# Step counter that paces the background work (units, delayed adds) beside the dense pipeline

A Trainium2 kernel in Tile, reviewed for correctness before it was run.

## The reference

~~~python
import numpy as np
import jax
import jax.numpy as jnp
def _softmax(x, axis=-1):
    return jax.nn.softmax(x, axis=axis)
def _gelu(x):
    return jax.nn.gelu(x, approximate=True)
def _silu(x):
    return jax.nn.silu(x)
def _sigmoid(x):
    return jax.nn.sigmoid(x)
def _layernorm(x, axis=-1, eps=1e-05):
    m = jnp.mean(x, axis=axis, keepdims=True)
    v = jnp.var(x, axis=axis, keepdims=True)
    return (x - m) / jnp.sqrt(v + eps)
def _scatter_add(tgt, idx, src, axis=0):
    return tgt.at[idx].add(src)
def _segment_sum(src, seg, n):
    return jax.ops.segment_sum(src, seg, n)
kernel_name = 'mk_macaron_d1_jaxref_r8_b4f904'
def setup_inputs(seed: int=0):
    np.random.seed(seed)
    _w = jnp.asarray
    def _L0_attn_setup():
        import jax, jax.numpy as jnp
        import numpy as np
        B_, T_, D_ = (8, 512, 128)
        def _reference_tuple_inner(u, WA, WB, WAf, WBf, w1, w2, b, Wc):
            bsz, seq_len, _ = u.shape
            xf = jnp.concatenate([u[:, :1], jnp.einsum('btd,ed->bte', u[:, 1:], WB)], axis=1)
            xb = jnp.concatenate([jnp.einsum('btd,ed->bte', u[:, 1:], WBf), u[:, -1:]], axis=1)
            gamma = jax.nn.sigmoid(xf @ w1.T + xb @ w2.T + b)
            y = gamma * (xf + xb) + (1.0 - gamma) * u
            final_output = jax.nn.sigmoid(y @ Wc.T).reshape(bsz, seq_len)
            return (y, gamma, final_output)
        key = jax.random.key(seed)
        ks = jax.random.split(key, 9)
        s = 1.0 / np.sqrt(D_)
        return {'u': jax.random.normal(ks[0], (B_, T_, D_), dtype=jnp.float32), 'WA': jax.random.uniform(ks[1], (D_, D_), jnp.float32, -s, s), 'WB': jax.random.uniform(ks[2], (D_, D_), jnp.float32, -s, s), 'WAf': jax.random.uniform(ks[3], (D_, D_), jnp.float32, -s, s), 'WBf': jax.random.uniform(ks[4], (D_, D_), jnp.float32, -s, s), 'w1': jax.random.uniform(ks[5], (1, D_), jnp.float32, -s, s), 'w2': jax.random.uniform(ks[6], (1, D_), jnp.float32, -s, s), 'b': jnp.zeros((1,), dtype=jnp.float32), 'Wc': jax.random.uniform(ks[7], (1, D_), jnp.float32, -s, s)}
    _L0_attn_in = _L0_attn_setup()
    def _L0_ffn_setup():
        import jax, jax.numpy as jnp
        import numpy as np
        TOP_K = 8
        key = jax.random.key(seed)
        ks = jax.random.split(key, 6)
        B, S, D, F, E = (2, 128, 128, 64, 64)
        x = jax.random.normal(ks[0], (B, S, D), dtype=jnp.float32)
        centroids = jax.random.normal(ks[1], (E, D), dtype=jnp.float32) * 0.05
        expert_biases = jnp.zeros((E,), dtype=jnp.float32)
        Ws_up = jax.random.normal(ks[2], (D, F), dtype=jnp.float32) / np.sqrt(D)
        Ws_down = jax.random.normal(ks[3], (F, D), dtype=jnp.float32) / np.sqrt(F)
        W_up = jax.random.normal(ks[4], (E, D, F), dtype=jnp.float32) / np.sqrt(D)
        W_down = jax.random.normal(ks[5], (E, F, D), dtype=jnp.float32) / np.sqrt(F)
        return {'x': x, 'centroids': centroids, 'expert_biases': expert_biases, 'Ws_up': Ws_up, 'Ws_down': Ws_down, 'W_up': W_up, 'W_down': W_down}
    _L0_ffn_in = _L0_ffn_setup()
    _d = {'L0_attn_u': _L0_attn_in['u'], 'L0_attn_WA': _L0_attn_in['WA'], 'L0_attn_WB': _L0_attn_in['WB'], 'L0_attn_WAf': _L0_attn_in['WAf'], 'L0_attn_WBf': _L0_attn_in['WBf'], 'L0_attn_w1': _L0_attn_in['w1'], 'L0_attn_w2': _L0_attn_in['w2'], 'L0_attn_b': _L0_attn_in['b'], 'L0_attn_Wc': _L0_attn_in['Wc'], 'L0_ffn_centroids': _L0_ffn_in['centroids'], 'L0_ffn_expert_biases': _L0_ffn_in['expert_biases'], 'L0_ffn_Ws_up': _L0_ffn_in['Ws_up'], 'L0_ffn_Ws_down': _L0_ffn_in['Ws_down'], 'L0_ffn_W_up': _L0_ffn_in['W_up'], 'L0_ffn_W_down': _L0_ffn_in['W_down']}
    _x0 = _d['L0_attn_u']
    _d['L0_attn_u'] = jax.random.normal(jax.random.fold_in(jax.random.key(seed), 1), (8, 512, 128), dtype=_x0.dtype)
    del _x0
    return _d
def reference(L0_attn_u, L0_attn_WA, L0_attn_WB, L0_attn_WAf, L0_attn_WBf, L0_attn_w1, L0_attn_w2, L0_attn_b, L0_attn_Wc, L0_ffn_centroids, L0_ffn_expert_biases, L0_ffn_Ws_up, L0_ffn_Ws_down, L0_ffn_W_up, L0_ffn_W_down):
    def _L0_attn_ref(u, WA, WB, WAf, WBf, w1, w2, b, Wc):
        import jax, jax.numpy as jnp
        import numpy as np
        B_, T_, D_ = (8, 512, 128)
        def _reference_tuple_inner(u, WA, WB, WAf, WBf, w1, w2, b, Wc):
            bsz, seq_len, _ = u.shape
            xf = jnp.concatenate([u[:, :1], jnp.einsum('btd,ed->bte', u[:, 1:], WB)], axis=1)
            xb = jnp.concatenate([jnp.einsum('btd,ed->bte', u[:, 1:], WBf), u[:, -1:]], axis=1)
            gamma = jax.nn.sigmoid(xf @ w1.T + xb @ w2.T + b)
            y = gamma * (xf + xb) + (1.0 - gamma) * u
            final_output = jax.nn.sigmoid(y @ Wc.T).reshape(bsz, seq_len)
            return (y, gamma, final_output)
        return _reference_tuple_inner(u, WA, WB, WAf, WBf, w1, w2, b, Wc)[0]
    def _L0_ffn_ref(x, centroids, expert_biases, Ws_up, Ws_down, W_up, W_down):
        import jax, jax.numpy as jnp
        import numpy as np
        TOP_K = 8
        B, S, D = x.shape
        E = centroids.shape[0]
        T = B * S
        xf = x.reshape(T, D)
        shared = jax.nn.silu(xf @ Ws_up) @ Ws_down
        aff = xf @ centroids.T
        biased = aff + expert_biases
        _, idx = jax.lax.top_k(biased, TOP_K)
        sel = jnp.take_along_axis(aff, idx, axis=1)
        w = jax.nn.sigmoid(sel)
        w = w / (jnp.sum(w, axis=-1, keepdims=True) + 1e-08)
        cw = jnp.zeros((T, E), dtype=x.dtype).at[jnp.arange(T)[:, None], idx].add(w)
        h = jax.nn.silu(jnp.einsum('td,edf->etf', xf, W_up))
        y = jnp.einsum('etf,efd->etd', h, W_down)
        routed = jnp.einsum('etd,te->td', y, cw)
        return (shared + routed).reshape(B, S, D)
    x = L0_attn_u
    x = x + 0.5 * _L0_ffn_ref(_layernorm(x, axis=-1), L0_ffn_centroids, L0_ffn_expert_biases, L0_ffn_Ws_up, L0_ffn_Ws_down, L0_ffn_W_up, L0_ffn_W_down)
    x = x + _L0_attn_ref(_layernorm(x, axis=-1), L0_attn_WA, L0_attn_WB, L0_attn_WAf, L0_attn_WBf, L0_attn_w1, L0_attn_w2, L0_attn_b, L0_attn_Wc)
    x = x + 0.5 * _L0_ffn_ref(_layernorm(x, axis=-1), L0_ffn_centroids, L0_ffn_expert_biases, L0_ffn_Ws_up, L0_ffn_Ws_down, L0_ffn_W_up, L0_ffn_W_down)
    return x
_drawn_inputs = setup_inputs
def setup_inputs(seed=0):
    import zlib
    import numpy as np
    out = dict(_drawn_inputs(seed))
    spreads = {'L0_ffn_expert_biases': (0.0, 0.1)}
    factors = {}
    for name, (base, spread) in spreads.items():
        noise = np.random.default_rng([zlib.crc32(name.encode()), seed]).standard_normal(out[name].shape)
        drawn = base * np.exp(spread * noise) if base else spread * noise
        out[name] = jnp.asarray(drawn.astype(out[name].dtype))
    for name, factor in factors.items():
        out[name] = (out[name] * factor).astype(out[name].dtype)
    return out
~~~

## The kernel before

This version deadlocked:

~~~text
DeadlockException: Deadlock detected!
Tile back_7163 (needed by I-7168, InstDMACopy from kernel.py::687) is waiting for a slot of tag 'back' (without tag= or offset=, a tile's tag is its name) of pool 'back' (bufs=6); all of that tag's slots are held by back_7102, back_7108, back_7115, back_7122, back_7129, back_7157.
Tile cw147_7276 (needed by I-7277, InstDMACopy from kernel.py::303) is waiting for a slot of tag 'cw' of pool 'cwp' (bufs=6); all of that tag's slots are held by cw141_6945, cw142_6981, cw143_7013, cw144_7140, cw145_7197, cw146_7233.
If the tiles on a line above must be live at the same time, raise bufs= for their tag or give some of them another tag.
  line 873, in kernel: with _tile.TileContext(nc) as tc:
~~~

~~~python
from collections import deque
from contextlib import ExitStack
import concourse.bass as bass
import concourse.tile as tile
from concourse import mybir
from concourse.bass_types import dram_disjoint_views
from concourse.masks import make_identity
from concourse._compat import with_exitstack
F32 = mybir.dt.float32
I32 = mybir.dt.int32
AF = mybir.ActivationFunctionType
ALU = mybir.AluOpType
AX = mybir.AxisListType
P = 128
EPS_LN = 1e-5
EPS_W = 1e-8
LOWEST = -3.4028234663852886e38
GROUP = 2
SCALE_LAG = 12
DOWN_LAG = 14
CW_BUFS = 6
FIRST = 11
SHARED = (16, 24)
HID_BUFS = DOWN_LAG + 2
CHUNKS = [(0, (5, 6, 7))]
DENSE = [(0, s) for s in range(5)] + [(1, s) for s in range(8)]
LATER_X = (5, 2, 6, 7, 3, 4)
CHUNK_DELAY = 6
QUAD = 4
UNIT_LAG = 4
UNIT_PERIOD = 3
POOL_RATE = 1.25
BACK_BUFS = 6
ADD_LAG = 4
@with_exitstack
def macaron_kernel(
    ctx: ExitStack,
    tc: tile.TileContext,
    x: bass.AP,
    wb: bass.AP,
    wbf: bass.AP,
    w1: bass.AP,
    w2: bass.AP,
    b: bass.AP,
    centroids: bass.AP,
    expert_biases: bass.AP,
    ws_up: bass.AP,
    ws_down: bass.AP,
    w_up: bass.AP,
    w_down: bass.AP,
    out: bass.AP,
):
    nc = tc.nc
    B, T, D = x.shape
    E, _, F = w_up.shape
    NT = T // P
    NP = E // 2
    NG = NP // GROUP
    D1 = D + 1
    K = 8
    H = T // 2
    NH = NT // 2
    assert D == P and 2 * F == P and E == F and NT == 4 and NP % GROUP == 0
    const = ctx.enter_context(tc.tile_pool(name="const", bufs=1))
    resid = ctx.enter_context(tc.tile_pool(name="resid", bufs=1))
    norm = ctx.enter_context(tc.tile_pool(name="norm", bufs=2))
    route = ctx.enter_context(tc.tile_pool(name="route", bufs=2))
    small = ctx.enter_context(tc.tile_pool(name="small", bufs=4))
    cwp = ctx.enter_context(tc.tile_pool(name="cwp", bufs=CW_BUFS))
    hid = ctx.enter_context(tc.tile_pool(name="hid", bufs=HID_BUFS))
    unit = ctx.enter_context(tc.tile_pool(name="unit", bufs=2))
    chunk = ctx.enter_context(tc.tile_pool(name="chunk", bufs=1))
    back = ctx.enter_context(tc.tile_pool(name="back", bufs=BACK_BUFS))
    dram = ctx.enter_context(tc.tile_pool(name="dram", bufs=2, space=bass.MemoryType.DRAM))
    ps_up = ctx.enter_context(tc.tile_pool(name="ps_up", bufs=2, space=bass.MemoryType.PSUM))
    ps_y = ctx.enter_context(tc.tile_pool(name="ps_y", bufs=2, space=bass.MemoryType.PSUM))
    ps_m = ctx.enter_context(tc.tile_pool(name="ps_m", bufs=1, space=bass.MemoryType.PSUM))
    ps_un = ctx.enter_context(tc.tile_pool(name="ps_un", bufs=2, space=bass.MemoryType.PSUM))
    ctx.enter_context(tc.manual_schedule())
    xs = [
        resid.tile([P, NT, D], F32, tag=f"x{s}", name=f"x{s}") for s in range(B)
    ]
    ident = const.tile([P, P], F32, name="ident")
    make_identity(nc, ident)
    minus_half = const.tile([P, NT], F32, name="minus_half")
    nc.gpsimd.memset(minus_half, -0.5)
    warm = const.tile([P, 1], F32, name="warm")
    nc.scalar.activation(warm, ident[:, 0:1], AF.Silu)
    def load_x(s, a=0, e=NT):
        src = x[s].rearrange("(n p) d -> p n d", p=P)
        nc.sync.dma_start(out=xs[s][:, a:e, :], in_=src[:, a:e, :])
    wup = const.tile([P, E, F], F32, name="wup")
    wdn = const.tile([P, E, D], F32, name="wdn")
    wsl = const.tile([P, 2, 2, F], F32, name="wsl")
    wsdn = const.tile([P, D], F32, name="wsdn")
    cent = const.tile([E, D], F32, name="cent")
    bias_bc = const.tile([P, E], F32, name="bias_bc")
    wb_sb = const.tile([D, D], F32, name="wb_sb")
    wbf_sb = const.tile([D, D], F32, name="wbf_sb")
    w12 = const.tile([P, 2, D], F32, name="w12")
    w12c = const.tile([D, 2], F32, name="w12c")
    b_bc = const.tile([P, 1], F32, name="b_bc")
    def load_up(e0, e1):
        nc.sync.dma_start(
            out=wup[:, e0:e1, :], in_=w_up[e0:e1].rearrange("e d f -> d e f")
        )
    def load_down(e0, e1, odd):
        dst = wdn.rearrange("f (q two) d -> two f q d", two=2)[odd]
        src = w_down[e0:e1].rearrange("(q two) f d -> two f q d", two=2)
        for k in range(2):
            nc.sync.dma_start(
                out=dst[k * F : (k + 1) * F, e0 // 2 : e1 // 2, :], in_=src[k ^ odd]
            )
    load_x(0, 0, NH)
    load_x(0, NH, NT)
    nc.sync.dma_start(out=cent, in_=centroids)
    for k in range(2):
        nc.sync.dma_start(out=wsl[:, k, k, :], in_=ws_up)
    load_up(0, E // 8)
    nc.sync.dma_start(out=bias_bc, in_=expert_biases.partition_broadcast(P))
    load_up(E // 8, E // 4)
    load_up(E // 4, E // 2)
    load_up(E // 2, E)
    load_x(1)
    load_down(0, E // 2, 0)
    def load_rest():
        for k in range(2):
            nc.sync.dma_start(out=wsdn[k * F : (k + 1) * F, :], in_=ws_down)
        yield
        load_down(E // 2, E, 0)
        yield
        yield
        for s in LATER_X[:2]:
            load_x(s)
            yield
        nc.sync.dma_start(out=wb_sb, in_=wb)
        nc.sync.dma_start(out=wbf_sb, in_=wbf)
        nc.sync.dma_start(out=w12[:, 0, :], in_=w1[0].partition_broadcast(P))
        nc.sync.dma_start(out=w12[:, 1, :], in_=w2[0].partition_broadcast(P))
        with nc.allow_non_contiguous_dma(reason="two columns, once"):
            nc.sync.dma_start(out=w12c[:, 0:1], in_=w1.rearrange("o d -> d o"))
            nc.sync.dma_start(out=w12c[:, 1:2], in_=w2.rearrange("o d -> d o"))
        nc.sync.dma_start(out=b_bc, in_=b.partition_broadcast(P))
        yield
        for s in LATER_X[2:]:
            load_x(s)
            yield
            yield
        for e in range(0, E, E // 8):
            load_down(e, e + E // 8, 1)
            yield
            yield
    def transposed(dst, src, rows):
        ps = ps_un.tile([P, 512], F32, tag="un", name="turn_ps")
        nc.tensor.transpose(ps[:, :rows], src, ident[:rows, :rows])
        nc.scalar.copy(dst, ps[:, :rows])
    turn_ps = ps_un.tile([P, 512], F32, tag="un", name="cent_ps")
    nc.tensor.transpose(turn_ps[:, :E], cent, ident[:E, :E])
    for k in range(2):
        nc.scalar.copy(wsl[:, k, 1 - k, :], turn_ps[:, :E])
    mix_b = const.tile([P, D1], F32, name="mix_b")
    mix_bf = const.tile([P, D1], F32, name="mix_bf")
    half_b = const.tile([P, 1], F32, name="half_b")
    def make_mix():
        for k, (dst, src) in enumerate(((mix_b, wb_sb), (mix_bf, wbf_sb))):
            transposed(dst[:, :D], src, D)
            ps = ps_un.tile([P, 512], F32, tag="un", name="gate_ps")
            nc.tensor.matmul(
                ps[:, 0:1], lhsT=src, rhs=w12c[:, k : k + 1], start=True, stop=True
            )
            nc.scalar.copy(dst[:, D:D1], ps[:, 0:1])
            yield
        nc.scalar.mul(half_b, b_bc, 0.5)
    G4 = max(len(seqs) for _, seqs in CHUNKS) * NT
    UNITS = G4 * P * K // P + E
    ones = const.tile([P, P], F32, name="ones")
    nc.gpsimd.memset(ones, 1.0)
    below = const.tile([P, P], F32, name="below")
    nc.gpsimd.memset(below, 0.0)
    nc.gpsimd.affine_select(
        out=below,
        in_=below,
        compare_op=ALU.is_ge,
        fill=1.0,
        base=0,
        pattern=[[-1, P]],
        channel_multiplier=1,
    )
    upto = const.tile([E, E], F32, name="upto")
    nc.gpsimd.tensor_tensor(upto, below[:E, :E], ident[:E, :E], ALU.add)
    count = const.tile([E, UNITS], F32, name="count")
    nc.gpsimd.iota(
        count,
        pattern=[[1, UNITS]],
        base=0,
        channel_multiplier=0,
        allow_small_or_imprecise_dtypes=True,
    )
    first_row = const.tile([E, UNITS], F32, name="first_row")
    nc.gpsimd.tensor_scalar(first_row, count, float(P), None, ALU.mult)
    zeros = const.tile([P, D], F32, name="zeros")
    nc.gpsimd.memset(zeros, 0.0)
    def stats(src, name, parts=1):
        st = small.tile([P, NT, nc.vector.BN_STATS_DIM], F32, tag="st", name=f"st_{name}")
        mv = small.tile([P, NT, nc.vector.BN_AGGR_DIM], F32, tag="mv", name=f"mv_{name}")
        rstd = small.tile([P, NT], F32, tag="rstd", name=f"rstd_{name}")
        for part in range(parts):
            js = range(part * NT // parts, (part + 1) * NT // parts)
            for j in js:
                nc.vector.bn_stats(st[:, j, :], src[:, j, :])
            for j in js:
                nc.vector.bn_aggr(mv[:, j, :], st[:, j, :])
            at = slice(js[0], js[-1] + 1)
            nc.gpsimd.tensor_scalar(rstd[:, at], mv[:, at, 1], EPS_LN, None, ALU.add)
            nc.gpsimd.tensor_tensor(rstd[:, at], rstd[:, at], minus_half[:, at], ALU.pow)
        return mv, rstd
    def normed(src, mv, rstd, name, keep):
        pool, tag = (norm, "u") if keep is None else (chunk, f"su{keep}")
        u = pool.tile([P, NT, D1], F32, tag=tag, name=f"u_{name}")
        for j in range(NT):
            nc.vector.tensor_scalar(
                u[:, j, :D],
                src[:, j, :],
                mv[:, j, 0:1],
                rstd[:, j : j + 1],
                ALU.subtract,
                ALU.mult,
            )
        return u
    def turned(dst, src, name, parts=1):
        for part in range(parts):
            js = range(part * NT // parts, (part + 1) * NT // parts)
            ps = ps_un.tile([P, len(js) * P], F32, tag="un", name=f"ps_{name}_{part}")
            for n, j in enumerate(js):
                nc.tensor.transpose(ps[:, n * P : (n + 1) * P], src[:, j, :D], ident)
            dst(js[0] * P, (js[-1] + 1) * P, ps)
    def mix(s, stream, keep):
        xt = xs[s]
        mv, rstd = stats(xt, f"mix{s}")
        yield
        u = normed(xt, mv, rstd, f"mix{s}", keep)
        for k, j in ((0, 0), (1, NT - 1)):
            ew = norm.tile([P, D], F32, tag="ew", name=f"ew{s}_{k}", bufs=1)
            nc.vector.tensor_tensor(ew, u[:, j, :D], w12[:, k, :], ALU.mult)
            nc.vector.tensor_reduce(u[:, j, D:D1], ew, AX.X, ALU.add)
        yield
        yield
        ut = norm.tile([P, T + 1], F32, tag=f"mix{stream}", name=f"mixt{s}", bufs=1)
        nc.gpsimd.memset(ut[:, 0:1], 0.0)
        nc.gpsimd.memset(ut[:, T : T + 1], 0.0)
        turned(lambda a, e, ps: nc.scalar.copy(ut[:, 1:T], ps[:, 1:T]), u, f"mixt{s}")
        yield
        yield
        for half in range(NT // 2):
            pfb = ps_m.tile([P, 2, D1], F32, tag=stream, name=f"pfb{s}_{half}")
            for k in range(2):
                j = 2 * half + k
                nc.tensor.matmul(
                    pfb[:, k, :],
                    lhsT=ut[:, j * P : (j + 1) * P],
                    rhs=mix_b,
                    start=True,
                    stop=False,
                )
                nc.tensor.matmul(
                    pfb[:, k, :],
                    lhsT=ut[:, j * P + 1 : (j + 1) * P + 1],
                    rhs=mix_bf,
                    start=False,
                    stop=True,
                )
            k, j, at = ((0, 0, 0), (1, NT - 1, P - 1))[half]
            nc.vector.scalar_tensor_tensor(
                pfb[:, k, :], u[:, j, :], ident[:, at : at + 1], pfb[:, k, :], ALU.mult, ALU.add
            )
            gam = small.tile([P, 2], F32, tag="gam", name=f"gam{s}_{half}")
            nc.scalar.activation(gam, pfb[:, :, D], AF.Tanh, bias=half_b, scale=0.5)
            yield
            sg = small.tile([P, 2], F32, tag="sg", name=f"sg{s}_{half}")
            nc.vector.tensor_scalar(sg, gam, 0.5, 0.5, ALU.mult, ALU.add)
            rest = small.tile([P, 2], F32, tag="rest", name=f"rest{s}_{half}")
            nc.vector.tensor_scalar(rest, gam, -0.5, 0.5, ALU.mult, ALU.add)
            for k in range(2):
                j = 2 * half + k
                nc.vector.scalar_tensor_tensor(
                    xt[:, j, :], pfb[:, k, :D], sg[:, k : k + 1], xt[:, j, :], ALU.mult, ALU.add
                )
                nc.vector.scalar_tensor_tensor(
                    xt[:, j, :], u[:, j, :D], rest[:, k : k + 1], xt[:, j, :], ALU.mult, ALU.add
                )
            yield
    items = DENSE
    uts = {}
    shared = {}
    cw_ts = {}
    cw_tiles = {}
    finished = set()
    def load_cw(g):
        i, q = divmod(g, NG)
        t = cwp.tile([P, GROUP, T], F32, tag="cw", name=f"cw{g}")
        rows = cw_ts[i][:, GROUP * q : GROUP * (q + 1), :]
        for e in range(2):
            nc.sync.dma_start(
                out=t[e * F : (e + 1) * F, :, :].rearrange("p g t -> p (g t)"),
                in_=rows[e].rearrange("g t -> (g t)").partition_broadcast(F),
            )
        cw_tiles[g] = t
    class Item:
        pass
    def front(it, layer, s, name, parts=1, keep=None):
        if layer == 1:
            yield from mix(s, "a" if keep is None else "b", keep)
        mv, rstd = stats(xs[s], f"f{name}", parts)
        yield
        u = normed(xs[s], mv, rstd, f"f{name}", keep)
        it.u = u
        yield
        yield
        tag, bufs = ("ut", 2) if keep is None else ("mixb", 1)
        utt = norm.tile([P, T + 1], F32, tag=tag, name=f"ut{name}", bufs=bufs)
        ut = utt[:, :T]
        turned(lambda a, e, ps: nc.scalar.copy(ut[:, a:e], ps), u, f"ft{name}", parts)
        it.ut = ut
        yield
        sl = ps_un.tile([P, 2, H], F32, tag="un", name=f"sl{name}")
        tag, bufs = ("hsh", 4) if keep is None else ("hshb", 1)
        hsh = small.tile([P, H], F32, tag=tag, name=f"hsh{name}", bufs=bufs)
        lg = route.tile([P, H], F32, tag="lg", name=f"lg{name}")
        for k in range(2):
            nc.tensor.matmul(
                sl[:, k, :],
                lhsT=wsl[:, k, :, :].rearrange("d a f -> d (a f)"),
                rhs=ut[:, k * H : (k + 1) * H],
                start=True,
                stop=True,
            )
        for k in range(2):
            at, other = slice(k * F, (k + 1) * F), slice((1 - k) * F, (2 - k) * F)
            nc.vector.tensor_copy(lg[other, :], sl[other, k, :])
            nc.scalar.activation(hsh[at, :], sl[at, k, :], AF.Silu)
        it.hsh = hsh
        it.lg = lg
        yield
    def routing(it, name, half, stream, chosen=None):
        pa = ps_m.tile([P, NT, E], F32, tag=stream, name=f"pa{name}")
        for j in range(NH):
            nc.tensor.transpose(
                pa[:, 2 * j : 2 * j + 2, :].rearrange("p c e -> p (c e)"),
                it.lg[:, j * P : (j + 1) * P],
                ident,
            )
        yield
        biased = route.tile([P, NT, E], F32, tag="biased", name=f"biased{name}")
        nc.vector.tensor_tensor(
            biased, pa, bias_bc.unsqueeze(1).to_broadcast([P, NT, E]), ALU.add
        )
        sig = route.tile([P, NT, E], F32, tag="rsig", name=f"rsig{name}")
        nc.scalar.activation(sig, pa, AF.Sigmoid)
        top = route.tile([P, NT, 8], F32, tag="top", name=f"top{name}")
        left = route.tile([P, NT, E], F32, tag="left", name=f"left{name}")
        for j in range(NT):
            nc.vector.max(top[:, j, :], biased[:, j, :])
        yield
        for j in range(NT):
            nc.vector.match_replace(left[:, j, :], top[:, j, :], biased[:, j, :], LOWEST)
        yield
        if chosen is None:
            chosen = left
        if it.cw is None:
            it.cw = route.tile([P, NT, E], F32, tag="cw", name=f"cwtok{name}")
        cw = it.cw
        nc.vector.tensor_tensor(chosen, left, biased, ALU.not_equal)
        nc.vector.tensor_tensor(cw, sig, chosen, ALU.mult)
        yield
        tot = small.tile([P, NT], F32, tag="tot", name=f"tot{name}")
        nc.vector.tensor_reduce(tot, cw, AX.X, ALU.add)
        nc.vector.tensor_scalar(tot, tot, EPS_W, None, ALU.add)
        inv = small.tile([P, NT], F32, tag="inv", name=f"inv{name}")
        nc.vector.reciprocal(inv, tot)
        if half != 1.0:
            nc.vector.tensor_scalar(inv, inv, half, None, ALU.mult)
        nc.vector.tensor_tensor(
            cw, cw, inv.unsqueeze(2).to_broadcast([P, NT, E]), ALU.mult
        )
        yield
    def prep(i):
        layer, s = items[i]
        it = Item()
        it.cw = None
        for _ in front(it, layer, s, i, 2 if i == 0 else 1):
            yield
        uts[i] = it.ut
        shared[i] = it.hsh
        yield from routing(it, i, 1.0, "a")
        yield
        pc = ps_un.tile([P, H], F32, tag="un", name=f"pc{i}")
        for j in range(NH):
            nc.tensor.transpose(
                pc[:, j * P : (j + 1) * P],
                it.cw[:, 2 * j : 2 * j + 2, :].rearrange("p c e -> p (c e)"),
                ident,
            )
        cw_sb = route.tile([P, H], F32, tag="cw_sb", name=f"cw_sb{i}", bufs=1)
        nc.scalar.copy(cw_sb, pc)
        cw_t = dram.tile([2, NP, T], F32, tag="cw_t", name=f"cw_t{i}")
        for k in range(2):
            nc.sync.dma_start(
                out=cw_t[:, :, (1 - k) * H : (2 - k) * H].rearrange("two q t -> q two t"),
                in_=cw_sb[k * E : (k + 1) * E, :],
            )
        cw_ts[i] = cw_t
    def done(layer, s, at=slice(0, NT)):
        finished.add((layer, s))
        if layer == 1:
            dst = out[s].rearrange("(n p) d -> p n d", p=P)
            nc.sync.dma_start(out=dst[:, at, :], in_=xs[s][:, at, :])
    def finish(i, yt):
        layer, s = items[i]
        parts = 2 if i == len(items) - 1 else 1
        for part in range(parts):
            js = range(part * NT // parts, (part + 1) * NT // parts)
            po = ps_un.tile([P, len(js), D], F32, tag="un", name=f"po{i}_{part}")
            for n, j in enumerate(js):
                nc.tensor.transpose(po[:, n, :], yt[:, j * P : (j + 1) * P], ident)
            at = slice(js[0], js[-1] + 1)
            nc.vector.tensor_tensor(xs[s][:, at, :], po, xs[s][:, at, :], ALU.add)
            done(layer, s, at)
    class Chunk:
        pass
    pool_work = deque()
    coming_units = deque()
    def token_tile(r):
        j, c = divmod(r, 2)
        return j + (2 if c == 0 else 0)
    def at_rows(column):
        rows = small.tile([P, 1], I32, tag="rows", name="rows", bufs=8)
        nc.vector.tensor_copy(rows, column)
        return bass.IndirectOffsetOnAxis(ap=rows, axis=0)
    def sorted_chunk(n):
        layer, seqs = CHUNKS[n]
        for _ in range(CHUNK_DELAY if n == 0 else 0):
            yield
        while not all(layer == 0 or (0, s) in finished for s in seqs):
            yield
        ch = Chunk()
        g4 = len(seqs) * NT
        ch.units = g4 * K + E
        ch.rows = g4 * P * K
        ch.seqs, ch.layer, ch.n = seqs, layer, n
        xsort = nc.dram_tensor(f"xsort{n}", (ch.rows + P, D), F32, kind="Internal").ap()
        ch.xsort = xsort
        nc.sync.dma_start(out=xsort[ch.rows :, :], in_=zeros)
        ch.ysort = nc.dram_tensor(f"ysort{n}", (ch.units * P, D), F32, kind="Internal").ap()
        chosen = chunk.tile([P, G4, E], F32, tag="chosen", name=f"chosen{n}")
        weight = chunk.tile([P, G4, E], F32, tag="weight", name=f"weight{n}")
        sofar = chunk.tile([P, G4 + 1, E], F32, tag="sofar", name=f"sofar{n}")
        us = []
        nc.vector.tensor_scalar(sofar[:, 0, :], ones[:, :E], 0.0, None, ALU.mult)
        for q, s in enumerate(seqs):
            it = Item()
            it.cw = weight[:, q * NT : (q + 1) * NT, :]
            name = f"s{n}_{q}"
            for _ in front(it, layer, s, name, keep=q):
                yield
            us.append(it.u)
            for k in range(2):
                rows = slice(k * F, (k + 1) * F)
                ps = ps_un.tile([P, NH, D], F32, tag="un", name=f"sh{name}_{k}")
                for j in range(NH):
                    nc.tensor.matmul(
                        ps[:, j, :],
                        lhsT=it.hsh[rows, j * P : (j + 1) * P],
                        rhs=wsdn[rows, :],
                        start=True,
                        stop=True,
                    )
                at = slice(k * NH, (k + 1) * NH)
                nc.vector.scalar_tensor_tensor(
                    xs[s][:, at, :], ps, 0.5, xs[s][:, at, :], ALU.mult, ALU.add
                )
            yield
            yield from routing(it, name, 0.5, "b", chosen[:, q * NT : (q + 1) * NT, :])
            for r in range(q * NT, (q + 1) * NT):
                nc.vector.tensor_tensor(
                    sofar[:, r + 1, :], sofar[:, r, :], chosen[:, r, :], ALU.add
                )
            yield
        cps = ps_un.tile([P, 512], F32, tag="un", name=f"cps{n}")
        nc.tensor.matmul(cps[:E, :P], lhsT=sofar[:, g4, :], rhs=ones, start=True, stop=True)
        crep = chunk.tile([E, P], F32, tag="crep", name=f"crep{n}")
        nc.scalar.copy(crep, cps[:E, :P])
        yield
        over = chunk.tile([E, G4], F32, tag="over", name=f"over{n}")
        nc.vector.tensor_scalar(over[:, :g4], first_row[:, :g4], crep[:, 0:1], None, ALU.is_lt)
        num = chunk.tile([E, 1], F32, tag="num", name=f"num{n}")
        nc.vector.tensor_reduce(num, over[:, :g4], AX.X, ALU.add)
        nrep = chunk.tile([E, P], F32, tag="nrep", name=f"nrep{n}")
        nc.vector.tensor_scalar(nrep, ones[:E, :], num, float(P), ALU.mult, ALU.mult)
        short = chunk.tile([E, 1], F32, tag="short", name=f"short{n}")
        nc.vector.tensor_tensor(short, crep[:, 0:1], nrep[:, 0:1], ALU.subtract)
        yield
        eps = ps_un.tile([P, 512], F32, tag="un", name=f"eps{n}")
        nc.tensor.matmul(eps[:E, 0:1], lhsT=upto, rhs=num, start=True, stop=True)
        end = chunk.tile([E, 1], F32, tag="end", name=f"end{n}")
        nc.vector.tensor_copy(end, eps[:E, 0:1])
        behind = chunk.tile([E, UNITS], F32, tag="behind", name=f"behind{n}")
        nc.vector.tensor_scalar(
            behind[:, : ch.units], count[:, : ch.units], end, None, ALU.is_ge
        )
        yield
        ups = ps_un.tile([P, 2, 256], F32, tag="un", name=f"ups{n}")
        for k, lhsT in enumerate((short, ones[:E, 0:1])):
            nc.tensor.matmul(
                ups[0:1, k, : ch.units],
                lhsT=lhsT,
                rhs=behind[:, : ch.units],
                start=True,
                stop=True,
            )
        rowf = chunk.tile([1, UNITS], F32, tag="rowf", name=f"rowf{n}")
        nc.vector.tensor_tensor(
            rowf[:, : ch.units], ups[0:1, 0, : ch.units], first_row[0:1, : ch.units], ALU.add
        )
        ch.row = chunk.tile([1, UNITS], I32, tag="row", name=f"row{n}")
        nc.vector.tensor_scalar(
            ch.row[:, : ch.units], rowf[:, : ch.units], float(ch.rows), None, ALU.min
        )
        quads = ch.units // QUAD
        ch.expert = chunk.tile([1, UNITS // QUAD, QUAD + 2], I32, tag="expert", name=f"expert{n}")
        nc.vector.tensor_scalar(
            ch.expert[:, :quads, :QUAD],
            ups[0:1, 1, : ch.units].rearrange("o (q k) -> o q k", k=QUAD),
            float(E - 1),
            None,
            ALU.min,
        )
        nc.vector.tensor_scalar(
            ch.expert[:, :quads, QUAD:], ch.expert[:, :quads, 1:QUAD:2], 1, None, ALU.bitwise_xor
        )
        yield
        ch.place = []
        views = dram_disjoint_views(xsort, g4 * K)
        strict = below[:E, :E].unsqueeze(1).to_broadcast([E, NT, E])
        for q, s in enumerate(seqs):
            at = slice(q * NT, (q + 1) * NT)
            pos = ps_m.tile([P, 2, NT, E], F32, tag="b", name=f"pos{n}_{q}")
            for k, lhsT in enumerate((crep, nrep)):
                nc.tensor.matmul(
                    pos[:, k, :, :], lhsT=below, rhs=chosen[:, at, :], start=True, stop=False
                )
                nc.tensor.matmul(
                    pos[:, k, :, :], lhsT=ones, rhs=sofar[:, at, :], start=False, stop=False
                )
                nc.tensor.matmul(pos[:, k, :, :], lhsT=lhsT, rhs=strict, start=False, stop=True)
            yield
            key = chunk.tile([P, 2, NT, E], F32, tag="key", name=f"key{n}_{q}")
            for k in range(2):
                nc.vector.scalar_tensor_tensor(
                    key[:, k, :, :], pos[:, k, :, :], 1.0, chosen[:, at, :], ALU.add, ALU.mult
                )
            yield
            best = chunk.tile([P, 2, NT, K], F32, tag="best", name=f"best{n}_{q}")
            for k in range(2):
                for r in range(NT):
                    nc.vector.max(best[:, k, r, :], key[:, k, r, :])
                yield
            place = chunk.tile([P, 2, NT, K], I32, tag=f"place{q}", name=f"place{n}_{q}")
            nc.vector.tensor_scalar(place, best, -1.0, None, ALU.add)
            share = chunk.tile([P, NT, K], F32, tag=f"share{q}", name=f"share{n}_{q}")
            for r in range(NT):
                for k in range(K):
                    junk = small.tile([P, E], F32, tag="junk", name="junk", bufs=2)
                    nc.vector.scalar_tensor_tensor(
                        junk,
                        key[:, 0, r, :],
                        best[:, 0, r, k : k + 1],
                        weight[:, q * NT + r, :],
                        ALU.is_equal,
                        ALU.mult,
                        accum_out=share[:, r, k : k + 1],
                    )
                    if k % 4 == 3:
                        yield
            ch.place.append((place, share))
            for r in range(NT):
                for k in range(K):
                    pool_work.append(
                        lambda u=us[q], place=place, r=r, k=k, v=views[
                            (q * NT + r) * K + k
                        ]: nc.gpsimd.indirect_dma_start(
                            out=v,
                            out_offset=at_rows(place[:, 0, r, k : k + 1]),
                            in_=u[:, token_tile(r), :D],
                            in_offset=None,
                        )
                    )
        pool_work.append(lambda: coming_units.append(ch))
    def load_unit(ch, g):
        un = Item()
        un.ch, un.g = ch, g
        at = slice(QUAD * g, QUAD * (g + 1))
        _, rows = nc.values_load_multi_w_load_instructions(
            ch.row[0:1, at],
            engines=[mybir.EngineType.SP],
            min_val=0,
            max_val=ch.rows,
            skip_runtime_bounds_check_because="the rows are at most the last one here",
        )
        un.x = unit.tile([P, QUAD, D], F32, tag="ux", name=f"ux{ch.n}_{g}", bufs=3)
        for k in range(QUAD):
            nc.sync.dma_start(out=un.x[:, k, :], in_=ch.xsort[bass.ds(rows[k], P), :])
        return un
    def take(un, ks):
        if ks[0] == 0:
            _, un.experts = nc.values_load_multi_w_load_instructions(
                un.ch.expert[0:1, un.g, :],
                engines=[mybir.EngineType.Activation],
                min_val=0,
                max_val=E - 1,
                skip_runtime_bounds_check_because="the experts are at most the last one here",
            )
            un.wu = unit.tile([P, QUAD, F], F32, tag="uwu", name=f"uwu{un.ch.n}_{un.g}")
            un.wd = unit.tile([P, QUAD // 2, D], F32, tag="uwd", name=f"uwd{un.ch.n}_{un.g}")
        for k in ks:
            q, half = divmod(k, 2)
            at = slice(half * F, (half + 1) * F)
            e = bass.ds(un.experts[k], 1)
            nc.scalar.copy(un.wu[:, k, :], wup[:, e, :].rearrange("p a f -> p (a f)"))
            e = bass.ds(un.experts[QUAD + q if half else k], 1)
            nc.scalar.copy(un.wd[at, q, :], wdn[at, e, :].rearrange("p a f -> p (a f)"))
    def turn_unit(un):
        ps = ps_un.tile([P, QUAD, P], F32, tag="un", name="unx")
        for k in range(QUAD):
            nc.tensor.transpose(ps[:, k, :], un.x[:, k, :], ident)
        un.xt = unit.tile([P, QUAD, P], F32, tag="uxt", name=f"uxt{un.ch.n}_{un.g}")
        nc.scalar.copy(un.xt, ps)
    def up_unit(un):
        ps = ps_un.tile([P, QUAD // 2, P], F32, tag="un", name="unh")
        for k in range(QUAD):
            q, half = divmod(k, 2)
            nc.tensor.matmul(
                ps[half * F : (half + 1) * F, q, :],
                lhsT=un.wu[:, k, :],
                rhs=un.xt[:, k, :],
                start=True,
                stop=True,
            )
        un.h = unit.tile([P, QUAD // 2, P], F32, tag="uh", name=f"uh{un.ch.n}_{un.g}")
        nc.scalar.activation(un.h, ps, AF.Silu)
    def down_unit(un):
        two = [ps_un.tile([P, QUAD // 2, D], F32, tag="un", name="uny") for _ in range(2)]
        for k in range(QUAD):
            q, half = divmod(k, 2)
            rows = slice(half * F, (half + 1) * F)
            nc.tensor.matmul(
                two[half][:, q, :],
                lhsT=un.h[rows, q, :],
                rhs=un.wd[rows, q, :],
                start=True,
                stop=True,
            )
        un.y = unit.tile([P, QUAD // 2, 2, D], F32, tag="uy", name=f"uy{un.ch.n}_{un.g}")
        nc.scalar.copy(un.y[:, :, 0, :], two[0])
        nc.vector.tensor_copy(un.y[:, :, 1, :], two[1])
    def store_unit(un):
        dst = un.ch.ysort.rearrange("(u p) d -> p u d", p=P)
        nc.sync.dma_start(
            out=dst[:, QUAD * un.g : QUAD * (un.g + 1), :],
            in_=un.y.rearrange("p q a d -> p (q a) d"),
        )
        un.ch.stored += 1
        if un.ch.stored == un.ch.units // QUAD:
            combine(un.ch)
    sums = deque()
    def combine(ch):
        for q, s in enumerate(ch.seqs):
            place, share = ch.place[q]
            for r in range(NT):
                for k in range(K):
                    pool_work.append(
                        lambda s=s, r=r, k=k, place=place, share=share: gather(
                            ch, s, r, k, place, share
                        )
                    )
    def gather(ch, s, r, k, place, share):
        t = back.tile([P, D], F32, tag="back", name="back")
        nc.gpsimd.indirect_dma_start(
            out=t,
            out_offset=None,
            in_=ch.ysort,
            in_offset=at_rows(place[:, 1, r, k : k + 1]),
        )
        def add():
            j = token_tile(r)
            nc.vector.scalar_tensor_tensor(
                xs[s][:, j, :], t, share[:, r, k : k + 1], xs[s][:, j, :], ALU.mult, ALU.add
            )
            if k == K - 1 and r == NT - 1:
                done(ch.layer, s)
        sums.append((step + ADD_LAG, add))
    hs = {}
    ys = {}
    later = {}
    def up(n):
        i, pair = divmod(n, NP)
        ph = ps_up.tile([P, T], F32, tag="ph", name=f"ph{n}")
        w = wup[:, 2 * pair : 2 * pair + 2, :].rearrange("d e f -> d (e f)")
        nc.tensor.matmul(ph, lhsT=w, rhs=uts[i], start=True, stop=True)
        h = hid.tile([P, T], F32, tag="h", name=f"h{n}")
        nc.scalar.activation(h, ph, AF.Silu)
        hs[n] = h
    def scale(n):
        group, g = divmod(n, GROUP)
        h = hs[n]
        nc.vector.tensor_tensor(h, h, cw_tiles[group][:, g, :], ALU.mult)
        if g == GROUP - 1:
            cw_tiles.pop(group)
            if group + CW_BUFS < len(items) * NG:
                load_cw(group + CW_BUFS)
    def down(n):
        i, pair = divmod(n, NP)
        if pair == 0 and i not in ys:
            ys[i] = ps_y.tile([P, T], F32, tag="y", name=f"y{i}")
        nc.tensor.matmul(
            ys[i],
            lhsT=wdn[:, 2 * pair, :],
            rhs=hs.pop(n),
            start=pair == 0 and i % 2 == 0,
            stop=pair == NP - 1,
        )
        if i % 2 == 0 and pair in SHARED:
            last = i + 1 == len(items)
            if not last and i + 1 not in ys:
                ys[i + 1] = ps_y.tile([P, T], F32, tag="y", name=f"y{i + 1}")
            k = SHARED.index(pair)
            for at, item in sorted([(k, i)] + ([] if last else [(1 - k, i + 1)])):
                rows = slice(at * F, (at + 1) * F)
                nc.tensor.matmul(
                    ys[item][:, at * H : (at + 1) * H],
                    lhsT=wsdn[rows, :],
                    rhs=shared[item][rows, :],
                    start=item > i and k == 0,
                    stop=False,
                )
        if pair == NP - 1:
            yt = norm.tile([P, T], F32, tag="yt", name=f"yt{i}", bufs=1)
            y = ys.pop(i)
            if i == len(items) - 1:
                nc.scalar.mul(yt[:, :H], y[:, :H], 0.5)
                nc.vector.tensor_scalar(yt[:, H:], y[:, H:], 0.5, None, ALU.mult)
            else:
                nc.scalar.mul(yt, y, 0.5)
            later[n + 2] = lambda: finish(i, yt)
    total = len(items) * NP
    def beside():
        for n in range(len(CHUNKS)):
            yield from sorted_chunk(n)
    def unit_stages(un):
        return [
            (UNIT_LAG, lambda: take(un, range(0, 2))),
            (UNIT_LAG, lambda: turn_unit(un)),
            (UNIT_LAG + 1, lambda: take(un, range(2, QUAD))),
            (UNIT_LAG + 1, lambda: up_unit(un)),
            (UNIT_LAG + 2, lambda: down_unit(un)),
            (UNIT_LAG + 3, lambda: store_unit(un)),
        ]
    step = 0
    running = []
    credit = 0.0
    next_unit = 0
    current = None
    def background():
        nonlocal credit, next_unit, current
        for run in (loading, prepping):
            if run[0] is not None and next(run[0], run) is run:
                run[0] = None
        while sums and sums[0][0] <= step:
            sums.popleft()[1]()
        running.sort(key=lambda x: (x[0], x[1]))
        while running and running[0][0] <= step:
            running.pop(0)[2]()
        if current is None and coming_units:
            current = coming_units.popleft()
            current.g = current.stored = 0
            next_unit = step + 3
        if current is not None and step >= next_unit:
            un = load_unit(current, current.g)
            for at, what in unit_stages(un):
                running.append((step + at, len(running) + 100 * step, what))
            current.g += 1
            if current.g == current.units // QUAD:
                current = None
            next_unit = step + UNIT_PERIOD
        credit = min(credit + POOL_RATE, 4.0)
        while pool_work and credit >= 1.0:
            pool_work.popleft()()
            credit -= 1.0
    prepping = [None]
    loading = [None]
    coming = prep(0)
    while 0 not in shared:
        next(coming)
    mixing = make_mix()
    n = -1
    for n in range(total + DOWN_LAG):
        step = n
        i, pair = divmod(n, NP)
        if n < total:
            if pair == 0 and i > 0:
                for _ in coming or ():
                    pass
            if i > 0 and pair == 1 or i == 0 and pair == FIRST:
                for _ in coming or ():
                    pass
                if i == 0:
                    for g in range(CW_BUFS):
                        load_cw(g)
                    loading[0] = load_rest()
                    prepping[0] = beside()
                coming = prep(i + 1) if i + 1 < len(items) else None
                if i + 1 < len(items):
                    layer, s = items[i + 1]
                    while layer == 1 and (0, s) not in finished:
                        step += 1
                        background()
            up(n)
        if 0 <= n - SCALE_LAG < total:
            scale(n - SCALE_LAG)
        if n >= DOWN_LAG:
            down(n - DOWN_LAG)
        if n - DOWN_LAG in later:
            later.pop(n - DOWN_LAG)()
        if coming is not None and n < total:
            next(coming, None)
        if i == 1 and n < total:
            next(mixing, None)
        background()
    for k in sorted(later):
        later[k]()
    while prepping[0] or pool_work or running or current or coming_units or sums:
        step += 1
        background()
_INS = [
    "L0_attn_u",
    "L0_attn_WB",
    "L0_attn_WBf",
    "L0_attn_w1",
    "L0_attn_w2",
    "L0_attn_b",
    "L0_ffn_centroids",
    "L0_ffn_expert_biases",
    "L0_ffn_Ws_up",
    "L0_ffn_Ws_down",
    "L0_ffn_W_up",
    "L0_ffn_W_down",
]
_OUTS = [((8, 512, 128), "float32")]
def kernel(**inputs):
    import numpy as _np
    import concourse.bacc as _bacc
    import concourse.tile as _tile
    from concourse import mybir as _mybir
    from concourse.bass_utils import run_bass_kernel_spmd as _run
    nc = _bacc.Bacc("TRN2", target_bir_lowering=False, num_devices=1)
    arrays, args = {}, []
    for name in _INS:
        a = _np.ascontiguousarray(inputs[name])
        arrays[f"in_{name}_dram"] = a
        args.append(nc.dram_tensor(f"in_{name}_dram", a.shape, _mybir.dt.from_np(a.dtype), kind="ExternalInput").ap())
    for i, (shape, dtype) in enumerate(_OUTS):
        dt = _mybir.dt.from_np(_np.dtype(dtype))
        args.append(nc.dram_tensor(f"out_{i}_dram", shape, dt, kind="ExternalOutput").ap())
    with _tile.TileContext(nc) as tc:
        macaron_kernel(tc, *args)
    r = _run(nc, [arrays], core_ids=[0])
    return r.results[0]["out_0_dram"]
~~~

## The change

The kernel runs thirteen dense expert passes and, beside them, a sorted top-k path for sequences 5 to 7. The sorted path's unit stages and delayed adds are due at values of `step`. The change lets `background()` advance `step` itself, once per call, so the count only grows, whether the call comes from the main loop, the wait for a finished sequence or the final drain. A gather's add then comes exactly `ADD_LAG` background calls after it, and the six `back` buffers turn over at the planned rate.

~~~diff
--- before.py
+++ after.py
@@ -769,9 +769,10 @@
     credit = 0.0
     next_unit = 0
     current = None
     def background():
-        nonlocal credit, next_unit, current
+        nonlocal step, credit, next_unit, current
+        step += 1
         for run in (loading, prepping):
             if run[0] is not None and next(run[0], run) is run:
                 run[0] = None
         while sums and sums[0][0] <= step:
@@ -802,9 +803,8 @@
         next(coming)
     mixing = make_mix()
     n = -1
     for n in range(total + DOWN_LAG):
-        step = n
         i, pair = divmod(n, NP)
         if n < total:
             if pair == 0 and i > 0:
                 for _ in coming or ():
@@ -820,9 +820,8 @@
                 coming = prep(i + 1) if i + 1 < len(items) else None
                 if i + 1 < len(items):
                     layer, s = items[i + 1]
                     while layer == 1 and (0, s) not in finished:
-                        step += 1
                         background()
             up(n)
         if 0 <= n - SCALE_LAG < total:
             scale(n - SCALE_LAG)
@@ -837,9 +836,8 @@
         background()
     for k in sorted(later):
         later[k]()
     while prepping[0] or pool_work or running or current or coming_units or sums:
-        step += 1
         background()
 _INS = [
     "L0_attn_u",
     "L0_attn_WB",
~~~

## The check

The check is the build for the chip, then a run in the instruction-level simulator with its race detector on. The run must end, and the outputs must be finite and agree with the reference within bounds. The ways it can end:

A. it passes
B. a data race: two accesses to the same memory (SBUF, PSUM or DRAM) that nothing orders, a PSUM bank conflict among them
C. a semaphore race: a wait that different increments can meet, or an increment or clear that is not ordered with a wait and can change what the wait sees
D. deadlock or hang: instructions wait on each other for ever, whether the build finds the cycle, the simulator stops, or the run times out
E. NaN or inf turns up in an output or on the way
F. wrong values: finite, but they differ from the reference by more than the check allows
G. a read of memory that was never written or still holds another tile's data, or an access out of bounds
H. the build refuses the kernel: no space, an operand or instruction that the hardware rules do not allow, or a check of the builder such as low-precision accumulation
I. the chip stops the program with an error

## The review, before the run

**Old cycle.** Item 10 is `(1, 5)`, so at n = 289 the loop `while layer == 1 and (0, s) not in finished` runs. It used to push `step` about ten past n, and `step = n` then pulled it back. Adds queued at `step + ADD_LAG` fell due many trips late while gathers kept coming. The seventh `back` tile blocked Pool. `nc.gpsimd.memset(ut[:, 0:1], 0.0)` of mix 5 sat behind it, and Vector's `pfb` update at n = 294 needed that `ut`. The late adds were behind that update on Vector. Scale 283 was stuck there too, which matches cw147 waiting for cw141.

**New count.** `step` is assigned only at `step = 0` and in `background`, which declares it nonlocal. `gather` reads the same variable. Before n = 289 every due time shifts by one, so emission order there is unchanged.

**`back`, 6 slots, steady state.** Adds due are emitted before the gathers of the same call. Gathers from four consecutive calls are therefore live at most. At 1.25 per call the pattern is 1, 1, 1, 2, so at most 5 are live.

**`back`, burst: the least trusted place.** `credit` sits at 4.0 when `combine` fills `pool_work`. The calls then issue 4, 1, 1, 1, which is seven live tiles before the first add. The seventh gather makes Pool wait for an add that Vector reaches one call later. That closes a cycle only if Vector needs a later Pool result inside that trip.
- Scatters finish near n = 146. Forty quads at period 3 plus 7 put `combine` near n = 274.
- There `prep(9)` is in routing and its `pc` transpose, which have no Pool work.
- Even `stats` yields between its Pool `pow` and the Vector `normed`.
- The old build emitted this same burst and got past it, since its first blocked tile belongs to the n = 289 trip.
- On the next call four adds leave 3 live, and two gathers make 5.

**Wait loops.** Sequence 5 needs 32 gathers plus the lag, so the n = 289 loop runs about ten calls and ends. Sequence 6 finishes near n = 315, before 321. Sequence 7 finishes near 340, before 353. `done` runs inside the last add, so `mix` is emitted after every update of `xs[s]`.

**Other slots.**
- `h`: 15 live of 16.
- `rows`: 8 slots, each released by a DMA emitted just after its copy.
- `cw`: loaded after the scale that frees a slot; `cw_ts[i+1]` exists because `prep` is drained at pair 0.
- `ux`: 3 slots, loaded every 3 steps and read at +4. `uwu` and `uwd` are read by +6, and the next take is at +7.
- `ps_un` tiles are written and read within one step.
- PSUM adds up to 2+2+2+2 = 8 banks.

**PSUM accumulation.** `pos` and `pfb` close one group before the next `start` in that bank. An odd item's `y` starts with the shared matmul on one half. The other half is overwritten because its bits are clear, as the Trainium skill's PSUM page describes.

**Sorted path.** `below` is strict and `upto` inclusive. The row is 128u minus the padding, clipped to `ch.rows`, and 128 zero rows follow. All 12288 rows are scattered once, so no unit reads unwritten rows. Unit count 160 matches `UNITS`. Both `best` lists order by expert, so scatter and gather positions pair up. `token_tile` matches the half swap in `lg`.

**Loads.** `load_x(5)` comes at background call 4 and its first read at call 7. `wsdn` and the odd `wdn` loads precede their uses.

**DRAM order.** `xsort` is written through `dram_disjoint_views` and read through the base. `ysort` stores all precede the gathers in the code. This relies on Tile's tracking and is untouched by the change.

**Numerics.** All fp32; indices stay below 2^24. The sigmoid through tanh and the 0.5 factors agree with the reference.

The remaining doubt is that this configuration has never run past the build.

Chances: A 0.78, B 0.04, C 0.01, D 0.07, E 0.01, F 0.04, G 0.03, H 0.02, I 0.00.

Forecast: A.

## The result

The version failed with a data race.

~~~text
PsumBankConflict: PSUM bank conflict (core 0): PE WRITE(y12_8813) and the earlier PE WRITE(y12_8813) both use PSUM bank 2, partitions 0-31, and nothing orders them: the earlier instruction is PE instruction #1658 and engine PE is only synchronized with PE instructions through #1654. PSUM collision: two Tensor Engine matmuls from different row tiles (stationary operands at SBUF partitions 0 and 64, tiling mode 64x128) write the same PSUM bank quadrant (partitions 0-127 and 0-127) without ordering. The PE array runs different row tiles of one tiling mode concurrently; on trn2 this is NRT error 1004 (PSUM_COLLISION) at 4 or more fp32 columns per matmul and silently wrong sums at 1-2 columns. Order the two with a semaphore wait, or put them on different banks. (neuron-cc's scheduler fences such pairs, in a pass concourse does not run; Tile serializes the accesses to each PSUM bank.)
Prior Instruction I-8942 :  PE Matmult out=[dt.float32@y12_8813_set:[[512, 128], [1, 256]]] in=[dt.float32@hsh12_8523_set:[[256, 64], [1, 256]], dt.float32@wsdn_121_set:[[128, 64], [1, 128]]] start_tensor_calc=False stop_tensor_calc=False tile_size=(64, 128) tile_position=(0, 0)  update:S[PE_49]+=2
Current Instruction I-8966 :  PE Matmult out=[dt.float32@y12_8813_set+256:[[512, 128], [1, 256]]] in=[dt.float32@hsh12_8523_set+16384:[[256, 64], [1, 256]], dt.float32@wsdn_121_set+8192:[[128, 64], [1, 128]]] start_tensor_calc=False stop_tensor_calc=False tile_size=(64, 128) tile_position=(64, 0)  update:S[PE_49]+=9
~~~

## The repair

A later version passed the same check. Against the failing version:

~~~diff
--- before.py
+++ after.py
@@ -305,6 +305,8 @@
                 in_=rows[e].rearrange("g t -> (g t)").partition_broadcast(F),
             )
         cw_tiles[g] = t
+    def alone(i):
+        return i % 2 == 0 and i + 1 == len(items)
     class Item:
         pass
     def front(it, layer, s, name, parts=1, keep=None):
@@ -383,6 +385,22 @@
             cw, cw, inv.unsqueeze(2).to_broadcast([P, NT, E]), ALU.mult
         )
         yield
+    def shared_now(it, s, name):
+        for k in range(2):
+            rows = slice(k * F, (k + 1) * F)
+            ps = ps_un.tile([P, NH, D], F32, tag="un", name=f"sh{name}_{k}")
+            for j in range(NH):
+                nc.tensor.matmul(
+                    ps[:, j, :],
+                    lhsT=it.hsh[rows, j * P : (j + 1) * P],
+                    rhs=wsdn[rows, :],
+                    start=True,
+                    stop=True,
+                )
+            at = slice(k * NH, (k + 1) * NH)
+            nc.vector.scalar_tensor_tensor(
+                xs[s][:, at, :], ps, 0.5, xs[s][:, at, :], ALU.mult, ALU.add
+            )
     def prep(i):
         layer, s = items[i]
         it = Item()
@@ -391,6 +409,9 @@
             yield
         uts[i] = it.ut
         shared[i] = it.hsh
+        if alone(i):
+            shared_now(it, s, i)
+            yield
         yield from routing(it, i, 1.0, "a")
         yield
         pc = ps_un.tile([P, H], F32, tag="un", name=f"pc{i}")
@@ -463,21 +484,7 @@
             for _ in front(it, layer, s, name, keep=q):
                 yield
             us.append(it.u)
-            for k in range(2):
-                rows = slice(k * F, (k + 1) * F)
-                ps = ps_un.tile([P, NH, D], F32, tag="un", name=f"sh{name}_{k}")
-                for j in range(NH):
-                    nc.tensor.matmul(
-                        ps[:, j, :],
-                        lhsT=it.hsh[rows, j * P : (j + 1) * P],
-                        rhs=wsdn[rows, :],
-                        start=True,
-                        stop=True,
-                    )
-                at = slice(k * NH, (k + 1) * NH)
-                nc.vector.scalar_tensor_tensor(
-                    xs[s][:, at, :], ps, 0.5, xs[s][:, at, :], ALU.mult, ALU.add
-                )
+            shared_now(it, s, name)
             yield
             yield from routing(it, name, 0.5, "b", chosen[:, q * NT : (q + 1) * NT, :])
             for r in range(q * NT, (q + 1) * NT):
@@ -728,12 +735,11 @@
             start=pair == 0 and i % 2 == 0,
             stop=pair == NP - 1,
         )
-        if i % 2 == 0 and pair in SHARED:
-            last = i + 1 == len(items)
-            if not last and i + 1 not in ys:
+        if i % 2 == 0 and pair in SHARED and not alone(i):
+            if i + 1 not in ys:
                 ys[i + 1] = ps_y.tile([P, T], F32, tag="y", name=f"y{i + 1}")
             k = SHARED.index(pair)
-            for at, item in sorted([(k, i)] + ([] if last else [(1 - k, i + 1)])):
+            for at, item in sorted(((k, i), (1 - k, i + 1))):
                 rows = slice(at * F, (at + 1) * F)
                 nc.tensor.matmul(
                     ys[item][:, at * H : (at + 1) * H],
@@ -772,7 +778,7 @@
     def background():
         nonlocal step, credit, next_unit, current
         step += 1
-        for run in (loading, prepping):
+        for run in (loading, prepping, prepping):
             if run[0] is not None and next(run[0], run) is run:
                 run[0] = None
         while sums and sums[0][0] <= step:
~~~

## Which parts matter

Each of these was run through the same check:

- the repair without its part at lines 466 to 480 (from `for k in range(2):`) of the failing version: passed the check
- the repair without its part at lines 775 to 775 (from `for run in (loading, prepping):`) of the failing version: passed the check
- the repair without its part at lines 394 to 394 (from `yield from routing(it, i, 1.0, "a")`) of the failing version: gave wrong values ("output 0 (8, 512, 128): relative error 5.928e-02 (under 2e-2 is asked for); farthest at (7, 92, 54): 0.28779691457748413 for -1.1964373588562012")
- only the part of the repair at lines 308 to 308 (from `class Item:`) of the failing version: failed with a data race, as before
- only the part of the repair at lines 386 to 386 (from `def prep(i):`) of the failing version: failed with a data race, as before
- only the part of the repair at lines 775 to 775 (from `for run in (loading, prepping):`) of the failing version: failed with a data race, as before

## Why

**The fault.** It lies in `down`, which the change does not touch. Items are indexed 0 to 12. Item 12 is even and has no partner, so `last` is true and both of its shared matmuls go into its own `y`. At pair 16, `rows` is partitions 0 to 63 and columns 0 to 255 are written. At pair 24, `rows` is 64 to 127 and columns 256 to 511 are written.

These are two row tiles of mode 64x128. Each writes all 128 partitions of the bank that holds `y12`. That is the tool's pair: `tile_position=(0, 0)` against `tile_position=(64, 0)`. The checker wants PE to know that the first has completed, and being on the same engine does not count.

**Why only item 12.** The `y` of each of items 0 to 11 is also written from both row tiles, eight trips apart. There `up(n)` intervenes. `ps_up` has two buffers, so `up(n)` waits for the Silu of `up(n-2)`, and that Silu waited on PE. Pair 24 of an even item i up to 10, where the second writes to `y` of i and i + 1 are made, is down at n = 32i + 38, while ups are still running, so PE is synchronized well past pair 16.

For item 12, pair 16 comes at n = 400 + 14 = 414 and pair 24 at n = 408 + 14 = 422. The last up is n = 415. It waits on the Silu of up(413). Each later down waits for its own scaled `h`, at newest h408, whose up came earlier still.

**The tool's numbers fit.** Counting one PE instruction per matmul or transpose in code order up to item 12's first shared matmul:
- 415 ups, 401 downs and 25 shared matmuls;
- 130 from `prep` outside mixing, 96 from `mix`, 48 from `finish`;
- 5 from `cent` and `make_mix`, 58 from the sorted chunk, 480 from 40 quads of units.

The sum is 1658, the number of the earlier instruction. Four back, past down(400), up(414) and down(399), is up(413), number 1654. That is how far PE is said to be synchronized.

**The link to the change.** The earlier version failed at the build and never reached the simulator. The change let the kernel build and exposed lines that were already there. Whether the earlier version holds the same race at run time is not run.

**The repair.** The part that removes the race is the one in `down`: `and not alone(i)`. No row-tiled matmul now writes `y12`. The repair without the call of `shared_now` in `prep` got past the race detector and failed on values, at sequence 7, which is item 12's sequence. So skipping those matmuls is what clears the conflict, and the call puts the missing shared term back.

`shared_now` gives each row tile its own `ps_un` tile and adds half the result to `xs[s]` on Vector. For item 12 this is a cure: its two row tiles no longer share a `y` bank, so nothing there depends on later ups. Items 0 to 11 still rely on the ups between their two writes.

The definitions of `alone` and `shared_now` do nothing by themselves; each alone still raced. Replacing the chunk's inline code by a call is tidying, since the repair passed without it. `for run in (loading, prepping, prepping)` only paces the work: alone it still raced, and the repair passed without it. Leaving out both at once, or leaving out the `down` part alone, is not run.

**Not settled.** The checker did not count the full-array matmuls between the two as ordering them. Nothing shown says whether the hardware would.

## On a chip

Two row tiles of one mode that overlap on a bank and quadrant do harm: the Trainium skill's PSUM page records error 1004 at four or more fp32 columns, and these write 256. Here up(415) and eight full-array downs lie between the two, and the same page says matmuls start and complete in program order, so an actual collision on this path looks unlikely, though nothing shown measures it.

## The review in hindsight

The miss is in "**PSUM accumulation.** `pos` and `pfb` close one group before the next `start` in that bank. An odd item's `y` starts with the shared matmul on one half." That paragraph checked only the accumulate flags. It did not ask which SBUF partitions the operands start at, nor whether two matmuls on one engine into one bank are ordered.

Two lines would have shown the danger: `rows = slice(at * F, (at + 1) * F)` and the branch `[] if last else [(1 - k, i + 1)]`. Both halves of `wsdn` write every `y`; with 13 items the last is even, so `y12` gets both writes at its own pairs 16 and 24. Putting numbers on the tail, pair 24 at n = 422 against the last up at n = 415, shows that no later PE wait covers pair 16. The PSUM page states that different row tiles may not access one bank at the same time and that software must order them.

The review's effort went to the slots of `back`, and that part held: the build finished and the run reached item 12's last shared matmul. It also said the configuration "has never run past the build", which was a reason to read unchanged code as closely as the diff. B was given 0.04.

## What to carry to other kernels

When matmuls of one tiling mode contract over partitions 0 to 63 and 64 to 127, list every PSUM bank quadrant that both row tiles write, and find the wait or explicit drain that makes PE know the first is complete; sharing an engine is not enough for the checker. If that wait comes from neighbouring pipeline work, check the last trips, where that work has stopped, and a last item left without its partner. After a deadlock fix, code that never ran before is as new as the changed lines.
